# A change to a kernel

A Trainium2 kernel in raw Bass. Each change is traced through the code before it is run; then its result is given, and at the end why.

## The inputs

From the reference program:

~~~python
kernel_name = 'mk_macaron_d1_jaxref_r8_0c67c9'
_drawn_inputs = setup_inputs
def setup_inputs(seed: int=0):
    np.random.seed(seed)
    _w = jnp.asarray
    def _L0_attn_setup():
        import jax, jax.numpy as jnp
        import numpy as np
        BATCH, L, DM, N, R = (2, 256, 128, 16, 64)
        DT_MIN, DT_MAX = (0.001, 0.1)
        key = jax.random.key(seed)
        ks = jax.random.split(key, 6)
        x = jax.random.normal(ks[0], (BATCH, L, DM), jnp.float32)
        W_in = jax.random.normal(ks[1], (DM, 2 * N), jnp.float32) / np.sqrt(DM)
        b_in = jnp.zeros((2 * N,), jnp.float32)
        W_dt1 = jax.random.normal(ks[2], (DM, R), jnp.float32) / np.sqrt(DM)
        b_dt1 = jnp.zeros((R,), jnp.float32)
        dt_std = R ** (-0.5)
        W_dt2 = jax.random.uniform(ks[3], (R, DM), jnp.float32, minval=-dt_std, maxval=dt_std)
        u = jax.random.uniform(ks[4], (DM,), jnp.float32)
        dt0 = jnp.exp(u * (np.log(DT_MAX) - np.log(DT_MIN)) + np.log(DT_MIN))
        b_dt2 = dt0 + jnp.log(-jnp.expm1(-dt0))
        A_row = -(1.0 + jnp.arange(N, dtype=jnp.float32))
        A = jnp.tile(A_row[None, None, None, :], (1, 1, DM, 1))
        D = jnp.ones((DM,), jnp.float32)
        return {'x': x, 'W_in': W_in, 'b_in': b_in, 'W_dt1': W_dt1, 'b_dt1': b_dt1, 'W_dt2': W_dt2, 'b_dt2': b_dt2, 'A': A, 'D': D}
    _L0_attn_in = _L0_attn_setup()
    def _L0_ffn_setup():
        import jax, jax.numpy as jnp
        import numpy as np
        B, T, D = (1, 128, 128)
        E, S, H = (8, 2, 512)
        key = jax.random.key(seed)
        kx, kg, k1, k2, k3 = jax.random.split(key, 5)
        X = jax.random.normal(kx, (B, T, D), jnp.float32)
        Wg = jax.random.normal(kg, (D, E), jnp.float32) * 0.02
        bg = jnp.zeros((E,), jnp.float32)
        W1 = jax.random.normal(k1, (E, D, H), jnp.float32) * 0.02
        W3 = jax.random.normal(k3, (E, D, H), jnp.float32) * 0.02
        W2 = jax.random.normal(k2, (E, H, D), jnp.float32) * 0.02
        return {'X': X, 'Wg': Wg, 'bg': bg, 'W1': W1, 'W2': W2, 'W3': W3}
    _L0_ffn_in = _L0_ffn_setup()
    _d = {'L0_attn_x': _L0_attn_in['x'], 'L0_attn_W_in': _L0_attn_in['W_in'], 'L0_attn_b_in': _L0_attn_in['b_in'], 'L0_attn_W_dt1': _L0_attn_in['W_dt1'], 'L0_attn_b_dt1': _L0_attn_in['b_dt1'], 'L0_attn_W_dt2': _L0_attn_in['W_dt2'], 'L0_attn_b_dt2': _L0_attn_in['b_dt2'], 'L0_attn_A': _L0_attn_in['A'], 'L0_attn_D': _L0_attn_in['D'], 'L0_ffn_Wg': _L0_ffn_in['Wg'], 'L0_ffn_bg': _L0_ffn_in['bg'], 'L0_ffn_W1': _L0_ffn_in['W1'], 'L0_ffn_W2': _L0_ffn_in['W2'], 'L0_ffn_W3': _L0_ffn_in['W3']}
    _x0 = _d['L0_attn_x']
    _d['L0_attn_x'] = jax.random.normal(jax.random.fold_in(jax.random.key(seed), 1), (4, 1024, 128), dtype=_x0.dtype)
    del _x0
    return _d
def setup_inputs(seed=0):
    import zlib
    import numpy as np
    out = dict(_drawn_inputs(seed))
    spreads = {'L0_attn_b_in': (0.0, 0.8),
     'L0_attn_b_dt1': (0.0, 2.0),
     'L0_attn_D': (1.0, 0.2),
     'L0_ffn_bg': (0.0, 0.8)}
    factors = {'L0_ffn_Wg': 8.0, 'L0_ffn_W1': 8.0, 'L0_ffn_W2': 8.0, 'L0_ffn_W3': 8.0}
    for name, (base, spread) in spreads.items():
        noise = np.random.default_rng([zlib.crc32(name.encode()), seed]).standard_normal(out[name].shape)
        drawn = base * np.exp(spread * noise) if base else spread * noise
        out[name] = jnp.asarray(drawn.astype(out[name].dtype))
    for name, factor in factors.items():
        out[name] = (out[name] * factor).astype(out[name].dtype)
    return out
~~~

## The kernel

This version passes the check below. Parts that the changes do not touch are left out, as marked.

~~~python
import concourse.bass as bass
from concourse import mybir
from contextlib import ExitStack
F32 = mybir.dt.float32
I32 = mybir.dt.int32
BF16 = mybir.dt.bfloat16
F32R = mybir.dt.float32r
ALU = mybir.AluOpType
ACT = mybir.ActivationFunctionType
AX = mybir.AxisListType
P = 128
D = 128
SEQS, L = 4, 1024
T = SEQS * L
NT = T // P
TS = L // P
N = 16
R = 64
E, H = 8, 512
HC = H // P
S = 2
KT = S * T // P + E
BANK = 512
QN = T // BANK
EPS = 1e-5
BIG = 3.0e38
TINY = 1e-30
DT_MIN, DT_MAX = 1e-7, 1e6
def linker(dve, W):
    def link(ins):
        W["own_steps"] += 1
        ins.then_inc(W["own_step"], 1)
        dve.wait_ge(W["own_step"], W["own_steps"])
    return link
def macaron(nc, x, W_in, b_in, W_dt1, b_dt1, W_dt2, b_dt2, A, Dp, Wg, bg, W1, W2, W3, out):
    xw_dram = nc.dram_tensor("xw_dram", (S * T, D), F32).ap()
    y_dram = nc.dram_tensor("y_dram", (S * T + KT * P, D), F32).ap()
    with ExitStack() as whole:
        def sb(name, shape, dt=F32):
            return whole.enter_context(nc.sbuf_tensor(name, shape, dt))
        X = sb("X", [P, NT, D])
        XN = sb("XN", [P, NT, D])
        XT = sb("XT", [D, T])
        W1h, W1l = sb("W1h", [D, E * H], F32R), sb("W1l", [D, E * H], F32R)
        W3h, W3l = sb("W3h", [D, E * H], F32R), sb("W3l", [D, E * H], F32R)
        W2s = sb("W2s", [P, E * HC * D])
        ident = sb("ident", [P, P])
        ones = sb("ones", [P, P])
        before = sb("before", [P, P])
# ... lines 50 to 55 stand in the diff
        W_dt2s = sb("W_dt2s", [R, D])
        b_dt2c = sb("b_dt2c", [D, 1])
        As = sb("As", [D, N])
        Dc = sb("Dc", [D, 1])
        Ahalf = sb("Ahalf", [D, N])
        Ainv = sb("Ainv", [D, N])
        ids = sb("ids", [P, S, NT])
        rev = sb("rev", [P, E])
        iotaR = sb("iotaR", [P, P])
        iotaK = sb("iotaK", [P, KT])
# ... lines 66 to 71 stand in the diff
        w2_came = whole.enter_context(nc.semaphore("w2_came"))
        pick_made = whole.enter_context(nc.semaphore("pick_made"))
        own_step = whole.enter_context(nc.semaphore("own_step"))
        own_steps = 0
        W = dict(locals())
        for layer in range(2):
            with ExitStack() as ffn:
                def tb(name, shape, dt=F32):
                    return ffn.enter_context(nc.sbuf_tensor(f"{name}_{layer}", shape, dt))
                W["rowG"] = tb("rowG", [P, KT], I32)
                W["rowY"] = tb("rowY", [P, KT], I32)
                W["expertW"] = tb("expertW", [P, KT], I32)
                with nc.psum_tensor(f"psL_{layer}", [P, BANK], F32) as psL:
                    W["psL"] = psL
                    if layer == 0:
                        with nc.sbuf_tensor("W1raw", [D, E * H], F32) as W1raw, \
                                nc.sbuf_tensor("W3raw", [D, E * H], F32) as W3raw:
                            W["W1raw"], W["W3raw"] = W1raw, W3raw
                            load_and_constants(nc, W)
                            normalise(nc, W, "n0", loads=True, combines=False, scanned=False, gate=True)
                    else:
                        normalise(nc, W, "n1", loads=False, combines=False, scanned=True, gate=True)
                    route(nc, W, layer)
                experts(nc, W, layer)
            if layer == 0:
                normalise(nc, W, "nm", loads=False, combines=True, scanned=False, gate=False)
                with nc.sbuf_tensor("DT", [D, T], F32) as DT, nc.sbuf_tensor("Btok", [P, NT, N], F32) as Btok, \
                        nc.sbuf_tensor("BC3", [3 * 2 * N, T], BF16) as BC3:
                    W["DT"], W["Btok"], W["BC3"] = DT, Btok, BC3
                    steps(nc, W)
                    scan(nc, W)
        combine(nc, W)
# ... lines 104 to 109 stand in the diff
             (W["As"], W["A"].rearrange("a b d n -> (a b d) n")),
             (W["Dc"], W["Dp"].rearrange("(r a) -> r a", a=1))]
    W["small_all"] = 16 * len(small)
    with ExitStack() as c:
        made = c.enter_context(nc.semaphore("made"))
        block = c.enter_context(nc.Block())
        @block.sync
        def _(sp):
            for b in range(SEQS):
                sp.dma_start(W["X"][:, b * TS:(b + 1) * TS, :],
                             W["x"][b].rearrange("(i p) d -> p i d", p=P)).then_inc(W["came"][b], 16)
            for dst, src in small:
                sp.dma_start(dst[:, :], src).then_inc(W["small_came"], 16)
            for raw, src, came in ((W["W1raw"], W["W1"], W["w13_came"][0]), (W["W3raw"], W["W3"], W["w13_came"][1])):
                sp.dma_start(raw[:, :].rearrange("d (e h) -> d e h", e=E),
                             src.rearrange("e d h -> d e h")).then_inc(came, 16)
            sp.dma_start(W["W2s"][:, :].rearrange("p (e c d) -> p e c d", e=E, c=HC),
                         W["W2"].rearrange("e (c p) d -> p e c d", p=P)).then_inc(W["w2_came"], 16)
        @block.gpsimd
        def _(pool):
            nc.gpsimd.memset(W["ident"][:, :], 0.0).then_inc(made, 1)
            nc.gpsimd.memset(W["before"][:, :], 1.0).then_inc(made, 1)
            nc.gpsimd.memset(W["ones"][:, :], 1.0)
            pool.wait_ge(made, 2)
            nc.gpsimd.affine_select(out=W["ident"][:, :], in_=W["ident"][:, :], compare_op=ALU.not_equal,
                                    fill=1.0, base=0, pattern=[[-1, P]], channel_multiplier=1)
            nc.gpsimd.affine_select(out=W["before"][:, :], in_=W["before"][:, :], compare_op=ALU.is_gt,
                                    fill=0.0, base=0, pattern=[[1, P]], channel_multiplier=-1)
            nc.gpsimd.iota(W["ids"][:, :, :], pattern=[[T, S], [P, NT]], base=1, channel_multiplier=1,
                           allow_small_or_imprecise_dtypes=True)
            nc.gpsimd.iota(W["rev"][:, :], pattern=[[-1, E]], base=E, channel_multiplier=0,
                           allow_small_or_imprecise_dtypes=True)
            nc.gpsimd.iota(W["iotaR"][:, :], pattern=[[1, P]], base=0, channel_multiplier=0,
                           allow_small_or_imprecise_dtypes=True)
            nc.gpsimd.iota(W["iotaK"][:, :], pattern=[[1, KT]], base=0, channel_multiplier=0,
                           allow_small_or_imprecise_dtypes=True)
            nc.gpsimd.iota(W["padrow"][:, :], pattern=[[P, KT]], base=S * T + 1, channel_multiplier=1,
                           allow_small_or_imprecise_dtypes=True)
# ... lines 148 to 152 left out
def normalise(nc, W, tag, loads, combines, scanned, gate):
    per = BANK // P
    X, XN, XT, ident = W["X"], W["XN"], W["XT"], W["ident"]
    with ExitStack() as c:
        tb = lambda n, shape: c.enter_context(nc.sbuf_tensor(f"{n}_{tag}", shape, F32))
# ... lines 158 to 163 left out
        psT = [c.enter_context(nc.psum_tensor(f"psT{j}_{tag}", [P, BANK], F32)) for j in range(4)]
        sem = lambda n: c.enter_context(nc.semaphore(f"{n}_{tag}"))
        unit_ready, meaned, squared, var_ready, sd_ready, xn_ready, turned, copied = map(
            sem, "unit_ready meaned squared var_ready sd_ready xn_ready turned copied".split())
        adds = combines or scanned
        psV = [c.enter_context(nc.psum_tensor(f"psV{j}_{tag}", [P, BANK], F32)) for j in range(3)] if adds else None
        brought, added = (sem("brought"), sem("added")) if adds else (None, None)
        block = c.enter_context(nc.Block())
        parts = [(W["W1raw"], W["W1h"], W["W1l"]), (W["W3raw"], W["W3h"], W["W3l"])] if loads else []
        high_made = sem("high_made") if loads else None
        def seq(t, b):
            return t[:, TS * b:TS * (b + 1), :]
        if combines:
            @block.sync
            def _(sp):
                load_outputs(sp, W, ya)
        if loads:
            @block.gpsimd
            def _(pool):
                raw, high, low = parts[0]
                for e in range(E):
                    at = slice(e * H, (e + 1) * H)
                    pool.wait_ge(high_made, e + 1)
                    nc.gpsimd.tensor_tensor(low[:, at], raw[:, at], high[:, at], ALU.subtract)
        @block.vector
        def _(dve):
# ... lines 190 to 192 left out
            for b in range(SEQS + 1):
                if b < SEQS:
# ... lines 195 to 197 left out
                    if adds:
                        for q in (2 * b, 2 * b + 1):
                            at = X[:, q * per:(q + 1) * per, :]
                            more = psV[q % 3][:, :].rearrange("p (i d) -> p i d", d=D)
                            dve.wait_ge(brought, q + 1)
                            v.scalar_tensor_tensor(at, more, 0.5 if combines else 1.0, at, ALU.mult,
                                                   ALU.add).then_inc(added, 1)
                        dve.wait_ge(added, 2 * b + 2)
                    link(v.reduce_sum(less[:, cols], seq(X, b), axis=AX.X))
                    v.tensor_scalar(less[:, cols], less[:, cols], -1.0 / D, None, ALU.mult).then_inc(meaned, 1)
                if b >= 1:
                    cols = slice(TS * (b - 1), TS * b)
                    dve.wait_ge(squared, NT // SEQS * b)
                    v.tensor_scalar(rstd[:, cols], ssq[:, cols], 1.0 / D, EPS, ALU.mult, ALU.add).then_inc(var_ready, 1)
                    dve.wait_ge(sd_ready, b)
                    link(v.reciprocal(rstd[:, cols], rstd[:, cols]))
                    for i in range(TS * (b - 1), TS * b):
                        v.tensor_scalar(XN[:, i, :], X[:, i, :], less[:, i:i + 1], rstd[:, i:i + 1], ALU.add,
                                        ALU.mult).then_inc(xn_ready, 1)
            if loads:
                raw, high, low = parts[1]
                for e in range(E):
                    at = slice(e * H, (e + 1) * H)
                    dve.wait_ge(high_made, E + e + 1)
                    v.tensor_tensor(low[:, at], raw[:, at], high[:, at], ALU.subtract)
        @block.scalar
        def _(act):
            def copy_turned(q):
                act.wait_ge(turned, q + 1)
                nc.scalar.activation(XT[:, q * BANK:(q + 1) * BANK], psT[q % 4][:, :],
                                     ACT.Copy).then_inc(copied, 1)
            def take_high(m):
                raw, high, _low = parts[m]
                act.wait_ge(W["w13_came"][m], 16)
                for e in range(E):
                    at = slice(e * H, (e + 1) * H)
                    nc.scalar.activation(high[:, at], raw[:, at], ACT.Copy).then_inc(high_made, 1)
            act.wait_ge(unit_ready, 1)
            nc.scalar.activation(unit[:, :], unit[:, :], ACT.Sqrt)
            for b in range(SEQS + 1):
# ... lines 238 to 241 left out
                if b < SEQS:
                    act.wait_ge(meaned, b + 1)
                    for i in range(TS * b, TS * (b + 1)):
                        nc.scalar.activation(sq[:, i, :], X[:, i, :], ACT.Square, bias=less[:, i:i + 1],
# ... lines 246 to 254 left out
        def _(pe):
            def bring(q):
                if q >= 3:
                    pe.wait_ge(added, q - 2)
                if combines:
                    pe.wait_ge(W["came"][q // 2], 16 + 16 * S)
                    for s in range(S):
                        last = nc.tensor.matmul(psV[q % 3][:, :], ident[:, :],
                                                ya[:, s, q * per:(q + 1) * per, :].rearrange("p i d -> p (i d)"),
                                                start=(s == 0), stop=(s == S - 1))
                else:
                    for i in range(q * per, (q + 1) * per):
                        last = nc.tensor.transpose(psV[q % 3][:, i % per * P:(i % per + 1) * P],
                                                   XT[:, i * P:(i + 1) * P], ident[:, :])
                last.then_inc(brought, 1)
            def gates(q):
                pe.wait_ge(copied, q + 1)
                for i in range(q * per, (q + 1) * per):
                    nc.tensor.matmul(W["psL"][:, i * E:(i + 1) * E], XT[:, i * P:(i + 1) * P], W["Wgs"][:, :],
# ... lines 274 to 280 left out
            for b in range(SEQS):
                for q in (2 * b, 2 * b + 1):
                    pe.wait_ge(xn_ready, per * (q + 1))
                    if q >= 4:
                        pe.wait_ge(copied, q - 3)
                    for j in range(per):
                        last = nc.tensor.transpose(psT[q % 4][:, j * P:(j + 1) * P], XN[:, q * per + j, :],
                                                   ident[:, :])
                    last.then_inc(turned, 1)
                if adds:
                    for q in range(AHEAD + 2 * b, min(AHEAD + 2 * b + 2, QN)):
# ... lines 292 to 295 left out
            if gate:
                gates(QN - 2)
                gates(QN - 1)
def load_outputs(sp, W, ya):
    rows = W["y_dram"][0:S * T, :].rearrange("(s i p) d -> p s i d", s=S, p=P)
    for b in range(SEQS):
        for s in range(S):
            at = slice(TS * b, TS * (b + 1))
            sp.dma_start(ya[:, s, at, :], rows[:, s, at, :]).then_inc(W["came"][b], 16)
def add_outputs(nc, dve, link, W, ya, b):
    at = slice(TS * b, TS * (b + 1))
    X = W["X"]
    dve.wait_ge(W["came"][b], 16 + 16 * S * 2)
    link(nc.vector.tensor_tensor(ya[:, 0, at, :], ya[:, 0, at, :], ya[:, 1, at, :], ALU.add))
    link(nc.vector.scalar_tensor_tensor(X[:, at, :], ya[:, 0, at, :], 0.5, X[:, at, :], ALU.mult, ALU.add))
def route(nc, W, layer):
# ... lines 312 to 314 left out
    with ExitStack() as c:
        tb = lambda n, shape, dt=F32: c.enter_context(nc.sbuf_tensor(f"{n}_{layer}", shape, dt))
# ... lines 317 to 340 left out
        psA = c.enter_context(nc.psum_tensor(f"psA_{layer}", [P, BANK], F32))
        psB = c.enter_context(nc.psum_tensor(f"psB_{layer}", [P, BANK], F32))
        psR = c.enter_context(nc.psum_tensor(f"psR_{layer}", [P, BANK], F32))
        sem = lambda n: c.enter_context(nc.semaphore(f"{n}_{layer}"))
        gap, expd, w_ready, xw_ready, xw_stored, chosen_ready, ranked, tile_hot, hot, used = map(
            sem, "gap expd w_ready xw_ready xw_stored chosen_ready ranked tile_hot hot used".split())
        block = c.enter_context(nc.Block())
        @block.tensor
        def _(pe):
            pe.wait_ge(chosen_ready, 1)
            flat = chosen[:, :, :].rearrange("p e i -> p (e i)")
            nc.tensor.matmul(psA[:, 0:E * NT], W["before"][:, :], flat, start=True, stop=True)
            nc.tensor.matmul(psB[:, 0:E * NT], W["ones"][:, :], flat, start=True, stop=True).then_inc(ranked, 1)
            for ch in range(NCH):
                pe.wait_ge(hot, ch + 1)
                for j in range(CH):
                    last = nc.tensor.matmul(psR[:, 0:KT], ohR[:, ch % 2, j, :], ohK[:, ch % 2, j, :],
                                            start=(ch == 0 and j == 0), stop=(ch == NCH - 1 and j == CH - 1))
                last.then_inc(used, 1)
        @block.scalar
        def _(act):
# ... lines 362 to 364 left out
            for s in range(S):
                for i in range(NT):
                    nc.scalar.activation(xw[:, s, i, :], XN[:, i, :], ACT.Copy,
                                         scale=w[:, s, i:i + 1]).then_inc(xw_ready, 1)
        @block.sync
        def _(sp):
            rows = W["xw_dram"].rearrange("(s i p) d -> p s i d", s=S, p=P)
            for s in range(S):
                for b in range(SEQS):
                    at = slice(TS * b, TS * (b + 1))
                    sp.wait_ge(xw_ready, s * NT + TS * (b + 1))
                    sp.dma_start(rows[:, s, at, :], xw[:, s, at, :]).then_inc(xw_stored, 16)
            sp.wait_ge(xw_stored, 16 * S * SEQS)
        if layer == 0:
            @block.gpsimd
            def _(pool):
                nc.gpsimd.memset(W["pick"][:, :, :], 0.0).then_inc(W["pick_made"], 1)
                for g in range(3):
                    pool.wait_ge(W["pick_made"], 1 + g)
                    rows = W["pick"][g * 2 * N:(g + 1) * 2 * N, :, :]
                    nc.gpsimd.affine_select(out=rows, in_=rows, compare_op=ALU.not_equal, fill=1.0, base=0,
                                            pattern=[[-1, 2 * N], [0, P]],
                                            channel_multiplier=1).then_inc(W["pick_made"], 1)
        @block.vector
        def _(dve):
            link = linker(dve, W)
            v = nc.vector
            def over_e(t):
                return t.unsqueeze(2).to_broadcast([P, NT, E])
            revB = rev[:, :].unsqueeze(1).to_broadcast([P, NT, E])
            if layer == 0:
                dve.wait_ge(W["small_came"], W["small_all"])
            link(v.tensor_tensor(lg[:, :, :], psL[:, 0:NT * E].rearrange("p (i e) -> p i e", e=E),
                                 W["bgB"][:, :].unsqueeze(1).to_broadcast([P, NT, E]), ALU.add))
            for s in range(S):
# ... lines 400 to 404 left out
                if s == 0:
                    link(v.scalar_tensor_tensor(lg[:, :, :], oh[0][:, :, :], -BIG, lg[:, :, :],
                                                ALU.mult, ALU.add))
            v.tensor_tensor(chosen[:, :, :].rearrange("p e i -> p i e"), oh[0][:, :, :], oh[1][:, :, :],
                            ALU.add).then_inc(chosen_ready, 1)
            v.tensor_tensor(m[1][:, :], m[1][:, :], m[0][:, :], ALU.subtract).then_inc(gap, 1)
            dve.wait_ge(expd, 1)
            link(v.tensor_scalar(mq[:, :], m[1][:, :], 1.0, None, ALU.add))
# ... lines 413 to 417 left out
            link(v.tensor_tensor_scan(flat(inc), flat(W["notfirst"]), flat(tot), 0.0, ALU.mult, ALU.add))
            link(v.tensor_tensor(flat(pos), flat(inc), flat(tot), ALU.subtract))
            link(v.tensor_tensor(flat(pos), flat(pos), psA[:, 0:E * NT], ALU.add))
            link(v.tensor_scalar(cnt[:, :], inc[:, :, NT - 1], float(P - 1), None, ALU.add))
            link(v.tensor_single_scalar(cnt[:, :], cnt[:, :], 7, ALU.arith_shift_right))
            link(v.tensor_copy(tiles[:, :], cnt[:, :]))
            link(v.tensor_tensor_scan(tend[:, :], W["ones"][:, 0:E], tiles[:, :], 0.0, ALU.mult, ALU.add))
            link(v.tensor_tensor(toff[:, :], tend[:, :], tiles[:, :], ALU.subtract))
            link(v.tensor_scalar(toff[:, :], toff[:, :], float(P), None, ALU.mult))
            link(v.tensor_tensor(pos[:, :, :], pos[:, :, :],
                                 toff[:, :].unsqueeze(2).to_broadcast([P, E, NT]), ALU.add))
# ... lines 429 to 435 left out
            link(v.scalar_tensor_tensor(pr[:, :, :], pk[:, :, :], -float(P), ppos[:, :, :], ALU.mult, ALU.add))
            for ch in range(NCH):
# ... lines 438 to 440 left out
                col = lambda t: t[:, s, i0:i0 + CH].unsqueeze(2)
                iK = W["iotaK"][:, :].unsqueeze(1).to_broadcast([P, CH, KT])
                o = ohK[:, ch % 2, :, :]
                v.tensor_tensor(o, iK, col(pk).to_broadcast([P, CH, KT]), ALU.is_equal).then_inc(tile_hot, 1)
                v.tensor_tensor(ohR[:, ch % 2, :, :], W["iotaR"][:, :].unsqueeze(1).to_broadcast([P, CH, P]),
                                col(pr).to_broadcast([P, CH, P]), ALU.is_equal)
                dve.wait_ge(tile_hot, ch + 1)
                v.tensor_tensor(o, o, col(ids).to_broadcast([P, CH, KT]), ALU.mult).then_inc(hot, 1)
            link(v.tensor_tensor(past[:, :, :], W["iotaK"][:, :].unsqueeze(2).to_broadcast([P, KT, E]),
                                 tend[:, :].unsqueeze(1).to_broadcast([P, KT, E]), ALU.is_ge))
# ... lines 451 to 454 left out
            link(v.scalar_tensor_tensor(W["rowY"][:, :], psR[:, 0:KT], -1.0, vrow[:, :], ALU.add, ALU.add))
            link(v.tensor_single_scalar(W["rowG"][:, :], W["rowY"][:, :], S * T - 1, ALU.bitwise_and))
def experts(nc, W, layer):
# ... lines 458 to 460 left out
    XCOLS = NT // (2 * J)
    X, XN = W["X"], W["XN"]
    rowG, rowY, expertW = W["rowG"], W["rowY"], W["expertW"]
    with ExitStack() as c:
        tb = lambda n, shape, dt=F32: c.enter_context(nc.sbuf_tensor(f"{n}_{layer}", shape, dt))
        ps = lambda n: c.enter_context(nc.psum_tensor(f"{n}_{layer}", [P, BANK], F32))
        sem = lambda n: c.enter_context(nc.semaphore(f"{n}_{layer}"))
# ... lines 468 to 481 left out
        gathered = [sem(f"gathered{j}") for j in range(J)]
        scattered = [sem(f"scattered{j}") for j in range(J)]
        gcol, ycol, x_turned, x_high, x_low, up_g, up_u, silu_ready, hid_ready, h_turned, h_copied, \
            y_ready, y_copied = map(sem, ("gcol ycol x_turned x_high x_low up_g up_u silu_ready hid_ready "
                                          "h_turned h_copied y_ready y_copied").split())
        block = c.enter_context(nc.Block())
# ... lines 488 to 526 left out
        def _(dve):
            def rest_x(k, j):
                wait(dve, x_high, k, 0)
                wait(dve, up_u, k, 2)
                nc.vector.tensor_tensor(xTl[j % 2][:, :], psX[:, 0:P], xTh[j % 2][:, :],
                                        ALU.subtract).then_inc(x_low, 1)
# ... lines 533 to 545 left out
            for k in range(2 * J):
# ... lines 547 to 550 left out
                at = slice(k * XCOLS, (k + 1) * XCOLS)
                nc.vector.scalar_tensor_tensor(X[:, at, :], XN[:, at, :], 0.5, X[:, at, :], ALU.mult, ALU.add)
# ... lines 553 to 565 left out
        def _(act):
            def copy_x(k, j):
                wait(act, x_turned, k, 0)
                wait(act, up_u, k, 2)
                nc.scalar.activation(xTh[j % 2][:, :], psX[:, 0:P], ACT.Copy).then_inc(x_high, 1)
# ... lines 571 to 574 left out
            def copy_h(k, j):
                wait(act, h_turned, k, 0)
                wait(act, y_ready, k, 2)
                nc.scalar.activation(hT[j % 2][:, :], psH[:, :], ACT.Copy).then_inc(h_copied, 1)
# ... lines 579 to 594 left out
        def _(pe):
            def turn_x(k, j, turn):
                pe.wait_ge(gathered[j], turn * 16 + 16)
                wait(pe, x_low, k, 1)
                nc.tensor.transpose(psX[:, 0:P], xg[j][:, :], W["ident"][:, :]).then_inc(x_turned, 1)
            def expert(k):
                return pe.value_load(expertW[0:1, bass.ds(k, 1)], min_val=0, max_val=E - 1)
            def up(k, j, e):
# ... lines 603 to 605 left out
                at = bass.ds(e * H, H)
                high, low, g, u = xTh[j % 2][:, :], xTl[j % 2][:, :], psG[j % 2][:, :], psU[j % 2][:, :]
                nc.tensor.matmul(g, high, W["W1h"][:, at], start=True, stop=False)
                nc.tensor.matmul(g, high, W["W1l"][:, at], start=False, stop=False)
                nc.tensor.matmul(u, high, W["W3h"][:, at], start=True, stop=False)
                nc.tensor.matmul(u, high, W["W3l"][:, at], start=False, stop=False)
                wait(pe, x_low, k, 0)
                nc.tensor.matmul(g, low, W["W1h"][:, at], start=False, stop=True).then_inc(up_g, 1)
                nc.tensor.matmul(u, low, W["W3h"][:, at], start=False, stop=True).then_inc(up_u, 1)
            def turn_h(k, j):
                wait(pe, hid_ready, k, 0)
                wait(pe, h_copied, k, 1)
                for q in range(HC):
                    last = nc.tensor.transpose(psH[:, q * P:(q + 1) * P], hid[j % 2][:, q * P:(q + 1) * P],
                                               W["ident"][:, :])
                last.then_inc(h_turned, 1)
            def down(k, j, e):
                wait(pe, h_copied, k, 0)
                wait(pe, y_copied, k, 2)
                for q in range(HC):
                    last = nc.tensor.matmul(psY[j % 2][:, 0:D], hT[j % 2][:, q * P:(q + 1) * P],
                                            W["W2s"][:, bass.ds(e * (HC * D) + q * D, D)],
                                            start=(q == 0), stop=(q == HC - 1))
                last.then_inc(y_ready, 1)
            def steps_of(tiles, turn):
                e = {0: expert(tiles[0][0])}
                for at, (k, j) in enumerate(tiles):
                    inside = not isinstance(k, int)
                    if inside or k < KT:
                        up(k, j, e[at])
                    if inside or k + AHEAD < KT:
                        turn_x(k + AHEAD, (j + AHEAD) % J, turn + (j + AHEAD) // J)
                    if at + 1 < len(tiles) and (inside or k + 1 < KT):
                        e[at + 1] = expert(tiles[at + 1][0])
                    if inside or 1 <= k <= KT:
                        turn_h(k - 1, j + 1)
                    if inside or k >= LAG:
                        down(k - LAG, j, e[at - LAG] if at >= LAG else expert(k - LAG))
            if layer == 0:
                pe.wait_ge(W["w2_came"], 16)
            turn_x(0, 0, 0)
            turn_x(1, 1, 0)
            steps_of([(k, k) for k in range(J)], 0)
            with pe.Fori(1, KT // J - 1) as turn:
                steps_of([(turn * J + j, j) for j in range(J)], turn)
            steps_of([(k, k - (KT - J)) for k in range(KT - J, KT + LAG)], KT // J - 1)
def combine(nc, W):
    X = W["X"]
    with ExitStack() as c:
        ya = c.enter_context(nc.sbuf_tensor("ya", [P, S, NT, D], F32))
        sem = lambda n: c.enter_context(nc.semaphore(n))
        sent = sem("sent")
        block = c.enter_context(nc.Block())
        W["summed_from"] = W["own_steps"]
        @block.vector
        def _(dve):
            link = linker(dve, W)
            for b in range(SEQS):
                add_outputs(nc, dve, link, W, ya, b)
        @block.sync
        def _(sp):
            load_outputs(sp, W, ya)
            res = W["out"].rearrange("b (i p) d -> p (b i) d", p=P)
            for b in range(SEQS):
                at = slice(TS * b, TS * (b + 1))
                sp.wait_ge(W["own_step"], W["summed_from"] + 2 * (b + 1))
                sp.dma_start(res[:, at, :], X[:, at, :]).then_inc(sent, 16)
            sp.wait_ge(sent, 16 * SEQS)
# ... lines 674 to 736 stand in the diff
                    act.wait_ge(low, q + 1)
                    if q >= 2:
# ... lines 739 to 806 stand in the diff
                    dve.wait_ge(ln_ready, q + 1)
                    v.tensor_tensor(cut(DT, q), cut(DT, q), cut(u, q), ALU.add).then_inc(added, 1)
                if q >= 1:
                    dve.wait_ge(added, q)
                    v.tensor_scalar(cut(DT, q - 1), cut(DT, q - 1), DT_MIN, DT_MAX, ALU.max, ALU.min)
def scan(nc, W):
    XT, DT, BC3 = W["XT"], W["DT"], W["BC3"]
    UN = T // BANK
    RING = 4
    PIECES = L // BANK
    BX_DVE = (7,)
    BX_TURN = (1, 5, 9, 13)
    BX_ACT = [n for n in range(N) if n not in BX_DVE]
    BX_POOL = [n for n in BX_ACT if n not in BX_TURN]
    PT = BANK // P
    with ExitStack() as c:
        tb = lambda n, shape, dt=F32: c.enter_context(nc.sbuf_tensor(n, shape, dt))
        ps = lambda n: c.enter_context(nc.psum_tensor(n, [P, BANK], F32))
        sem = lambda n: c.enter_context(nc.semaphore(n))
        pick, passed = W["pick"], W["passed"]
        th = [tb(f"th{j}", [D, BANK]) for j in range(RING)]
        bsb = [tb(f"bsb{j}", [D, BANK]) for j in range(2)]
        xb = tb("xb", [P, BANK])
        bxs = [tb(f"bxs{j}", [D, BANK]) for j in range(RING)]
        drv = [tb(f"drv{j}", [D, BANK]) for j in range(2)]
        h = [tb(f"h{j}", [D, BANK]) for j in range(2)]
        hc = [tb(f"hc{j}", [D, BANK]) for j in range(RING)]
        start = tb("start", [D, PIECES, N])
        abar = [ps(f"abar{j}") for j in range(RING)]
        psB, psY = ps("psBs"), ps("psYs")
        psC = [ps(f"psCs{j}") for j in range(2)]
        start_clear, b_there, b_kept, c_there, c_used, decayed, halved, h_kept, driven, bx_pool, bx_dve, xb_there, expm1_there, \
            recurred, c_summed, y_taken = map(
                sem, ("start_clear b_there b_kept c_there c_used decayed halved h_kept driven bx_pool "
                      "bx_dve xb_there expm1_there recurred c_summed y_taken").split())
        block = c.enter_context(nc.Block())
        def walk(*ops):
            def piece(u):
                for n in range(N):
                    for lead, op in ops:
                        du, dn = divmod(n + lead, N)
# ... lines 848 to 850 left out
        def run(eng, *ops):
# ... lines 852 to 860 left out
            for n in range(4):
                for lead, op in ops:
                    if n + lead < 0:
                        op(UN - 1, N + n + lead)
        def wait(eng, sem_, u, n, back=0, states=range(N)):
            du, dn = divmod(n - back, N)
# ... lines 867 to 878 left out
        def cols(t, u):
            return t[:, bass.ds(u * BANK, BANK)]
        @block.tensor
        def _(pe):
            def spread_b(u, n):
                if (n - 1) % N in BX_DVE:
# ... lines 885 to 887 left out
                if n in BX_TURN:
                    wait(pe, xb_there, u, n, 0, BX_TURN)
                    for i in range(PT):
                        last = nc.tensor.transpose(psB[:, i * P:(i + 1) * P], xb[:, i * P:(i + 1) * P],
                                                   W["ident"][:, :])
                    last.then_inc(b_there, 1)
                    return
                nc.tensor.matmul(psB[:, :], pick[:, n, :], cols(BC3, u), start=True, stop=True).then_inc(b_there, 1)
            def spread_c(u, n):
                wait(pe, c_used, u, n, 2)
                nc.tensor.matmul(psC[n % 2][:, :], pick[:, N + n, :], cols(BC3, u), start=True,
                                 stop=True).then_inc(c_there, 1)
            def sum_c(u, n):
# ... lines 901 to 903 left out
                nc.tensor.matmul(psY[:, :], W["ident"][:, :], hc[n % RING][:, :], start=(n == 0),
                                 stop=(n == N - 1)).then_inc(c_summed, 1)
            run(pe, (5, spread_b), (-2, sum_c), (1, spread_c))
        @block.scalar
        def _(act):
            def keep_h(u, n):
                wait(act, recurred, u, n)
                nc.scalar.activation(start[:, 1, n:n + 1], h[n % 2][:, BANK - 1:BANK], ACT.Copy).then_inc(h_kept, 1)
            def decay(u, n):
# ... lines 913 to 915 left out
                nc.scalar.activation(abar[n % RING][:, :], cols(DT, u), ACT.Exp,
                                     scale=W["As"][:, n:n + 1]).then_inc(decayed, 1)
                nc.scalar.activation(th[n % RING][:, :], cols(DT, u), ACT.Tanh,
                                     scale=W["Ahalf"][:, n:n + 1]).then_inc(halved, 1)
            def keep_b(u, n):
# ... lines 921 to 923 left out
                if n in BX_TURN:
                    wait(act, driven, u, n, RING)
                    nc.scalar.activation(bxs[n % RING][:, :], psB[:, :], ACT.Copy).then_inc(b_kept, 1)
                    return
                wait(act, bx_pool, u, n, 2, BX_POOL)
                nc.scalar.activation(bsb[n % 2][:, :], psB[:, :], ACT.Copy).then_inc(b_kept, 1)
            def rows_bx(u, n):
# ... lines 931 to 934 left out
                for i in range(PT):
                    at = bass.ds(u * PT + i, 1)
                    last = nc.scalar.activation(xb[:, i * P:(i + 1) * P],
                                                W["XN"][:, at, :].rearrange("p i d -> p (i d)"), ACT.Copy,
                                                scale=W["Btok"][:, at, n:n + 1].rearrange("p i n -> p (i n)"))
                last.then_inc(xb_there, 1)
            run(act, (-1, keep_h), (3, decay), (4, keep_b), (6, rows_bx))
        @block.gpsimd
        def _(pool):
# ... lines 944 to 949 left out
            def bx(u, n):
# ... lines 951 to 955 left out
                nc.gpsimd.tensor_tensor(bxs[n % RING][:, :], bsb[n % 2][:, :], cols(XT, u),
# ... lines 957 to 959 left out
        def _(dve):
            v = nc.vector
            def expm1(u, n):
                wait(dve, decayed, u, n)
                wait(dve, halved, u, n)
                v.scalar_tensor_tensor(th[n % RING][:, :], abar[n % RING][:, :], 1.0, th[n % RING][:, :], ALU.add,
                                       ALU.mult).then_inc(expm1_there, 1)
            def bx(u, n):
# ... lines 968 to 971 left out
                v.tensor_tensor(bxs[n % RING][:, :], psB[:, :], cols(XT, u), ALU.mult).then_inc(bx_dve, 1)
            def recur(u, n):
# ... lines 974 to 976 left out
                v.tensor_tensor_scan(h[n % 2][:, :], abar[n % RING][:, :], drv[n % 2][:, :],
                                     starts(u, n), ALU.mult, ALU.add).then_inc(recurred, 1)
# ... lines 979 to 988 left out
            def take_y(u, n):
                if n == N - 1:
                    wait(dve, c_summed, u, n)
                    v.scalar_tensor_tensor(cols(XT, u), cols(XT, u), W["Dc"][:, :], psY[:, :], ALU.mult,
                                           ALU.add).then_inc(y_taken, 1)
# ... lines 994 to 1013 left out
~~~

## The check

Each version is built for the chip and then run in the instruction-level simulator with its race detector on. The run must end, and the outputs must be finite and agree with the reference within bounds. A version can fail by a data race, a semaphore race, a deadlock, NaN or inf, wrong values, a read of memory that it has not written, or a refusal by the build. The simulator fills memory that was never written with NaN and refuses most reads of bytes that still belong to an earlier tile.

## Change 1, to the kernel above

~~~diff
--- before.py
+++ after.py
@@ -50,6 +50,7 @@
         Wgs = sb("Wgs", [D, E])
         bgB = sb("bgB", [P, E])
         W_ins = sb("W_ins", [D, 2 * N])
+        b_inc = sb("b_inc", [2 * N, 1])
         pick = sb("pick", [3 * 2 * N, 2 * N, P], BF16)
         W_dt1s = sb("W_dt1s", [D, R])
         b_dt1c = sb("b_dt1c", [R, 1])
@@ -66,6 +67,7 @@
         padrow = sb("padrow", [P, KT])
         notfirst = sb("notfirst", [P, E, NT])
         came = [whole.enter_context(nc.semaphore(f"came{b}")) for b in range(SEQS)]
+        bc_packed = [whole.enter_context(nc.semaphore(f"bc_packed{j}")) for j in range(3)]
         passed = whole.enter_context(nc.semaphore("passed"))
         small_came = whole.enter_context(nc.semaphore("small_came"))
         w13_came = [whole.enter_context(nc.semaphore(f"w{m}_came")) for m in (1, 3)]
@@ -104,6 +106,7 @@
 def load_and_constants(nc, W):
     small = [(W["Wgs"], W["Wg"]), (W["bgB"], W["bg"].partition_broadcast(P)),
              (W["W_ins"], W["W_in"]),
+             (W["b_inc"], W["b_in"].rearrange("(r a) -> r a", a=1)),
              (W["W_dt1s"], W["W_dt1"]), (W["W_dt2s"], W["W_dt2"]),
              (W["b_dt1c"], W["b_dt1"].rearrange("(r a) -> r a", a=1)),
              (W["b_dt2c"], W["b_dt2"].rearrange("(r a) -> r a", a=1)),
@@ -674,63 +677,84 @@
 def steps(nc, W):
     XT, DT, BC3 = W["XT"], W["DT"], W["BC3"]
     C = 2 * N
-    RB = 4
+    RB = 3
+    per = BANK // P
     with ExitStack() as c:
         tb = lambda n, shape: c.enter_context(nc.sbuf_tensor(n, shape, F32))
         ps = lambda n: c.enter_context(nc.psum_tensor(n, [P, BANK], F32))
         sem = lambda n: c.enter_context(nc.semaphore(n))
-        W_in3 = tb("W_in3", [D, 3, C])
-        b_in3 = tb("b_in3", [3 * C, 1])
         rT = [tb(f"rT{j}", [R, BANK]) for j in range(2)]
-        bc = [tb(f"bc{j}", [3 * C, BANK]) for j in range(RB)]
+        bc = [tb(f"bc{j}", [C, BANK]) for j in range(RB)]
+        packed = tb("packed", [SEQS * C, L])
+        parts = [c.enter_context(nc.sbuf_tensor(f"part{j}", [SEQS * C, L], BF16)) for j in range(3)]
         u = tb("u", [D, T])
-        lost = [tb(f"lost{j}", [D, BANK]) for j in range(4)]
+        lost = [tb(f"lost{j}", [D, BANK]) for j in range(2)]
         psBt = ps("psBt")
         psr = [ps(f"psr{j}") for j in range(2)]
         psz = [ps(f"psz{j}") for j in range(2)]
         psbc = [ps(f"psbc{j}") for j in range(2)]
-        b3_loaded, w3_ready, low, low_c, bc_done, bc_taken, z_done, abs_ready, relu_ready, u_ready, ln_ready, \
-            lead_ready, rest_ready, mid_ready, last_ready, g_ready, lost_ready, base_ready, added, b_turned = map(
-                sem, ("b3_loaded w3_ready low low_c bc_done bc_taken z_done abs_ready relu_ready u_ready ln_ready "
-                      "lead_ready rest_ready mid_ready last_ready g_ready lost_ready base_ready added b_turned").split())
+        low, low_c, bc_done, bc_taken, z_done, abs_ready, relu_ready, u_ready, ln_ready, \
+            part_ready, rest_ready, parts_stored, g_ready, lost_ready, base_ready, added, b_turned = map(
+                sem, ("low low_c bc_done bc_taken z_done abs_ready relu_ready u_ready ln_ready "
+                      "part_ready rest_ready parts_stored g_ready lost_ready base_ready added b_turned").split())
         block = c.enter_context(nc.Block())
         cut = lambda t, q: t[:, q * BANK:(q + 1) * BANK]
+        bc_packed = W["bc_packed"]
         @block.sync
         def _(sp):
-            for g in range(3):
-                sp.dma_start(b_in3[g * C:(g + 1) * C, :],
-                             W["b_in"].rearrange("(c a) -> c a", a=1)).then_inc(b3_loaded, 16)
+            for q in range(QN):
+                b, half = q // 2, q % 2
+                sp.wait_ge(bc_taken, q + 1)
+                sp.dma_start(packed[b * C:(b + 1) * C, half * BANK:(half + 1) * BANK],
+                             bc[q % RB][:, :]).then_inc(bc_packed[q % RB], 16)
+            for j in range(3):
+                sp.wait_ge(part_ready, j + 1)
+                for b in range(SEQS):
+                    sp.dma_start(BC3[(2 - j) * C:(3 - j) * C, b * L:(b + 1) * L],
+                                 parts[j][b * C:(b + 1) * C, :]).then_inc(parts_stored, 16)
+            sp.wait_ge(parts_stored, 16 * 3 * SEQS)
         @block.tensor
         def _(pe):
+            def project_bc(q):
+                if q >= 2:
+                    pe.wait_ge(bc_taken, q - 1)
+                nc.tensor.matmul(psbc[q % 2][0:C, :], W["W_ins"][:, :], cut(XT, q), start=True,
+                                 stop=True).then_inc(bc_done, 1)
+            def turn_b(q):
+                pe.wait_ge(bc_taken, q + 1)
+                for i in range(per):
+                    at = (q * per + i) * N
+                    last = nc.tensor.transpose(psBt[:, at:at + N], bc[q % RB][0:N, i * P:(i + 1) * P],
+                                               W["ident"][0:N, 0:N])
+                last.then_inc(b_turned, 1)
             for q in range(QN + 1):
                 if q < QN:
                     if q >= 2:
                         pe.wait_ge(low_c, q - 1)
                     nc.tensor.matmul(psr[q % 2][0:R, :], W["W_dt1s"][:, :], cut(XT, q), start=True,
                                      stop=True).then_inc(low, 1)
-                    if q == 0:
-                        pe.wait_ge(w3_ready, 1)
-                    if q >= 2:
-                        pe.wait_ge(bc_taken, q - 1)
-                    nc.tensor.matmul(psbc[q % 2][0:3 * C, :], W_in3[:, :, :].rearrange("d g c -> d (g c)"),
-                                     cut(XT, q), start=True, stop=True).then_inc(bc_done, 1)
+                if 2 * q < QN:
+                    project_bc(2 * q)
+                    project_bc(2 * q + 1)
                 if q >= 1:
                     z = q - 1
+                    if 2 * z < QN:
+                        turn_b(2 * z)
+                        turn_b(2 * z + 1)
                     pe.wait_ge(low_c, z + 1)
                     if z >= 2:
                         pe.wait_ge(relu_ready, z - 1)
                     nc.tensor.matmul(psz[z % 2][:, :], W["W_dt2s"][:, :], rT[z % 2][:, :],
                                      start=True, stop=True).then_inc(z_done, 1)
-                    pe.wait_ge(bc_taken, z + 1)
-                    per = BANK // P
-                    for i in range(per):
-                        at = (z * per + i) * N
-                        last = nc.tensor.transpose(psBt[:, at:at + N], bc[z % RB][0:N, i * P:(i + 1) * P],
-                                                   W["ident"][0:N, 0:N])
-                    last.then_inc(b_turned, 1)
         @block.scalar
         def _(act):
-            act.wait_ge(b3_loaded, 48)
+            def take_bc(q):
+                act.wait_ge(bc_done, q + 1)
+                if q >= RB:
+                    act.wait_ge(bc_packed[q % RB], 16 * (q // RB))
+                    act.wait_ge(b_turned, q - RB + 1)
+                nc.scalar.activation(bc[q % RB][:, :], psbc[q % 2][0:C, :], ACT.Identity,
+                                     bias=W["b_inc"][:, :]).then_inc(bc_taken, 1)
             for q in range(QN + 1):
                 z = q - 1
                 if q < QN:
@@ -739,68 +763,62 @@
                         act.wait_ge(z_done, q - 1)
                     nc.scalar.activation(rT[q % 2][:, :], psr[q % 2][0:R, :], ACT.Identity,
                                          bias=W["b_dt1c"][:, :]).then_inc(low_c, 1)
+                if 2 * q < QN:
+                    take_bc(2 * q)
+                    take_bc(2 * q + 1)
                 if q >= 1:
                     act.wait_ge(z_done, z + 1)
                     nc.scalar.activation(cut(u, z), psz[z % 2][:, :], ACT.Abs,
                                          bias=W["b_dt2c"][:, :]).then_inc(abs_ready, 1)
-                if q < QN:
-                    act.wait_ge(bc_done, q + 1)
-                    if q >= RB:
-                        act.wait_ge(last_ready, q - RB + 1)
-                    nc.scalar.activation(bc[q % RB][:, :], psbc[q % 2][0:3 * C, :], ACT.Identity,
-                                         bias=b_in3[:, :]).then_inc(bc_taken, 1)
-                if q >= 1:
                     act.wait_ge(abs_ready, z + 1)
                     nc.scalar.activation(cut(u, z), cut(u, z), ACT.Exp, scale=-1.0).then_inc(u_ready, 1)
+            act.wait_ge(b_turned, QN)
+            nc.scalar.activation(W["Btok"][:, :, :].rearrange("p i n -> p (i n)"), psBt[:, :], ACT.Copy)
             for q in range(QN):
                 act.wait_ge(lost_ready, q + 1)
                 nc.scalar.activation(cut(u, q), cut(u, q), ACT.Ln, bias=1.0).then_inc(ln_ready, 1)
-            act.wait_ge(b_turned, QN)
-            nc.scalar.activation(W["Btok"][:, :, :].rearrange("p i n -> p (i n)"), psBt[:, :], ACT.Copy)
         @block.gpsimd
         def _(pool):
-            for q in range(QN + 3):
-                if q < QN:
-                    pool.wait_ge(lead_ready, q + 1)
-                    pool.wait_ge(b_turned, q + 1)
-                    b = bc[q % RB]
-                    nc.gpsimd.tensor_tensor(b[0:2 * C, :], b[0:2 * C, :], cut(BC3, q)[0:2 * C, :],
-                                            ALU.subtract).then_inc(rest_ready, 1)
-                if 1 <= q <= QN:
-                    pool.wait_ge(mid_ready, q)
-                    b, last = bc[(q - 1) % RB], cut(BC3, q - 1)[0:C, :]
-                    nc.gpsimd.tensor_tensor(last, b[0:C, :], last, ALU.subtract).then_inc(last_ready, 1)
-                if q >= 3:
-                    z = q - 3
-                    pool.wait_ge(g_ready, z + 1)
-                    nc.gpsimd.tensor_tensor(lost[z % 4][:, :], cut(u, z), lost[z % 4][:, :], ALU.subtract).then_inc(lost_ready, 1)
+            def rest(j):
+                pool.wait_ge(part_ready, j + 1)
+                nc.gpsimd.tensor_tensor(packed[:, :], packed[:, :], parts[j][:, :],
+                                        ALU.subtract).then_inc(rest_ready, 1)
+            for z in range(QN):
+                if z in (4, 6):
+                    rest(z // 2 - 2)
+                pool.wait_ge(g_ready, z + 1)
+                nc.gpsimd.tensor_tensor(lost[z % 2][:, :], cut(u, z), lost[z % 2][:, :],
+                                        ALU.subtract).then_inc(lost_ready, 1)
         @block.vector
         def _(dve):
             v = nc.vector
             v.tensor_scalar(W["Ahalf"][:, :], W["As"][:, :], 0.5, None, ALU.mult)
             v.reciprocal(W["Ainv"][:, :], W["As"][:, :])
-            v.tensor_copy(W_in3[:, :, :], W["W_ins"][:, :].unsqueeze(1).to_broadcast([D, 3, C])).then_inc(w3_ready, 1)
-            for q in range(QN + 4):
-                if q < QN:
-                    dve.wait_ge(bc_taken, q + 1)
-                    v.tensor_copy(cut(BC3, q)[0:3 * C, :], bc[q % RB][:, :]).then_inc(lead_ready, 1)
-                if 1 <= q <= QN:
+            def part(j):
+                if j == 0:
+                    for k in range(RB):
+                        dve.wait_ge(bc_packed[k], 16 * len(range(k, QN, RB)))
+                else:
+                    dve.wait_ge(rest_ready, j)
+                v.tensor_copy(parts[j][:, :], packed[:, :]).then_inc(part_ready, 1)
+            for q in range(1, QN + 3):
+                if q <= QN:
                     z = q - 1
                     dve.wait_ge(abs_ready, z + 1)
                     v.tensor_scalar(cut(DT, z), psz[z % 2][:, :], W["b_dt2c"][:, :], 0.0, ALU.add,
                                     ALU.max).then_inc(relu_ready, 1)
-                    dve.wait_ge(rest_ready, q)
-                    v.tensor_copy(cut(BC3, z)[0:2 * C, :], bc[z % RB][0:2 * C, :]).then_inc(mid_ready, 1)
                 if 2 <= q <= QN + 1:
                     z = q - 2
                     dve.wait_ge(u_ready, z + 1)
-                    if z >= 4:
-                        dve.wait_ge(base_ready, z - 3)
-                    v.tensor_scalar(lost[z % 4][:, :], cut(u, z), 1.0, -1.0, ALU.add, ALU.add).then_inc(g_ready, 1)
-                if q >= 4:
-                    z = q - 4
+                    if z >= 2:
+                        dve.wait_ge(base_ready, z - 1)
+                    v.tensor_scalar(lost[z % 2][:, :], cut(u, z), 1.0, -1.0, ALU.add, ALU.add).then_inc(g_ready, 1)
+                if q >= 3:
+                    z = q - 3
                     dve.wait_ge(lost_ready, z + 1)
-                    v.tensor_tensor(cut(DT, z), cut(DT, z), lost[z % 4][:, :], ALU.add).then_inc(base_ready, 1)
+                    v.tensor_tensor(cut(DT, z), cut(DT, z), lost[z % 2][:, :], ALU.add).then_inc(base_ready, 1)
+                if q in (5, 7, 9):
+                    part((q - 5) // 2)
             for q in range(QN + 1):
                 if q < QN:
                     dve.wait_ge(base_ready, q + 1)
~~~

### Trace

**1. Hunks in order.**
- `b_inc` [32,1] F32 is added to the whole-kernel SBUF; `bc_packed` adds three whole-kernel semaphores.
- `small` gains the `b_inc` load.
- `steps`, allocation: `RB` 4→3, `bc` [96,512]→[32,512], new `packed` [128,1024] F32, three `parts` [128,1024] BF16, `lost` 4→2; `W_in3` and `b_in3` go, with `b3_loaded`, `w3_ready`, `lead_ready`, `mid_ready`, `last_ready`.
- sync: 8 DMAs `bc`→`packed`, then 12 DMAs `parts`→`BC3`.
- tensor: `project_bc` and `turn_b` run in pairs over `psbc` and `psBt`.
- scalar: `take_bc` in pairs; the `Btok` copy moves before the Ln loop.
- gpsimd: two `rest` subtractions placed among the `lost` subtractions.
- vector: `part(j)` after q = 5, 7, 9; the `lost` ring has period 2.

**2. `b_inc`: who writes it, and who orders its read?** `W = dict(locals())` follows both new names, so `W["b_inc"]` and `W["bc_packed"]` exist. `small` has 10 entries, and `small_all = 16 * len(small)` becomes 160 by itself. The only printed wait, in `route`, uses `W["small_all"]`. Partial waits in the omitted lines of `normalise` are not visible. The read in `steps` comes blocks later, after the DVE wait for 160 in layer 0's `route`. The load `"(r a) -> r a"` matches 32 DRAM floats to [32,1]. As a bias for a [32,512] output on partitions 0–31, it has the right height.

**3. Space.** Whole-kernel bytes per partition:
- X, XN, XT: 49152; four weight halves: 65536; `W2s`: 16384.
- Three square constants: 1536; `Wgs` and `bgB`: 64; `W_ins`: 128; `pick`: 8192.
- `W_dt1s` 256, `W_dt2s` 512, the two dt biases 8, `As`/`Ahalf`/`Ainv` 192, `Dc` 4.
- `ids` 256, `rev` 32, `iotaR` 512, `iotaK` and `padrow` 576, `notfirst` 1024, `b_inc` 4.

The sum is 144368. DT 16384, Btok 2048 and BC3 8192 bring it to 170992. In `steps`: rT 4096, bc 6144, packed 4096, parts 6144, u 16384, lost 4096, which is 40960. The total is 211952. The Trainium skill's SBUF page gives about 208 KiB usable on trn2, about 212,800 bytes. That leaves about 850 bytes, and rounding up the few 4-byte tensors costs little. The peak fits, narrowly. PSUM takes 1+2+2+2 = 7 banks, as before.

**4. Can PE and ACT lock in the paired order?**
- q=0: PE projects 0 and 1; ACT takes 0 and 1.
- q=1: PE projects 2 (`bc_taken` ≥1) and 3 (≥2), then turns 0 and 1. ACT takes 2; `take_bc(3)` needs `bc_done` 4, `bc_packed[0]` 16 and `b_turned` 1, and `turn_b(0)` needs only `bc_taken` 1.
- q=2: projects 4 (≥3) and 5 (≥4), turns 2 and 3. ACT takes 4 (`b_turned` ≥2); `take_bc(5)` needs `b_turned` ≥3, met by `turn_b(2)`, which follows project 5 and needs nothing from take 4 or 5.
- q=3: projects 6 (≥5) and 7 (≥6), turns 4 and 5. `take_bc(6)` needs `b_turned` 4, already sent; `take_bc(7)` needs 5, from `turn_b(4)`, which waits on `bc_taken` 5.
- q=4: turns 6 and 7, so `b_turned` reaches 8.

`low_c` and `z_done` are produced before their later consumers: at q=2 ACT wants `z_done` 1, which PE sends at the end of its q=1. No cycle appears.

**5. The `bc` and `psbc` rings.** `bc[0]` is rewritten at q=3 and 6. The DMA reader is closed by `act.wait_ge(bc_packed[q % RB], 16 * (q // RB))`: 16, then 32. The PE reader is closed by `b_turned` ≥ q−2, which is exactly `turn_b(q-3)`. `psbc[q%2]` is rewritten only after `bc_taken` q−1, the reading of q−2.

**6. Do two DMAs share a semaphore in flight?** The DMA page warns that two in-flight transfers on one semaphore can mix their partial increments. DMA 3 on `bc_packed[0]` waits for `bc_taken` 4, and `take_bc(3)` already waited for DMA 0's full 16. Hence one transfer is in flight per semaphore, and each threshold has one set of increments. `parts_stored` is shared by twelve, but its only wait is the full `16 * 3 * SEQS` = 192.

**7. Is `packed` whole before `part(0)`?** q=0 fills rows 0–31, columns 0–511; q=7 fills rows 96–127, columns 512–1023; all eight blocks are distinct. DVE waits 48, 48 and 32 for indices {0,3,6}, {1,4,7}, {2,5}. All 8 transfers are covered.

**8. The residual chain.** `part(0)` gives `part_ready` 1; `rest(0)` rewrites `packed` and gives `rest_ready` 1; `part(1)` waits for it; `rest(1)` waits for `part_ready` 2; `part(2)` waits for `rest_ready` 2. Every read after write and write after read has a wait, including Pool's own two in-place passes. All operands are in SBUF, with matching 128 × 1024 shapes, so Pool may touch them. No `parts[j]` is written twice, so the SP transfers need only `part_ready`.

**9. Can Pool and DVE lock?** Pool does z=0..3, `rest(0)`, z=4,5, `rest(1)`, z=6,7.
- DVE at q=5 needs `lost_ready` 3, then sends part 0, whose inputs end with ACT's q=3.
- q=6 needs `lost_ready` 4, before `rest(0)`. q=7 needs 5, after `rest(0)`, whose part is already out; then part 1 waits for `rest_ready` 1.
- q=8 needs 6, before `rest(1)`. q=9 needs 7, after it, with part 1 out; then part 2. q=10 finishes z=7.

The order closes.

**10. Two `lost` slots enough?** At q=4, g for z=2 writes `lost[0]` after `base_ready` 1, which is the add of z=0, done at q=3. At q=9, z=7 writes slot 1 after `base_ready` 6, the add of z=5. In the same trip z=6's add uses slot 0. The DT add also follows relu through g, `g_ready` and `lost_ready`; VectorE is strict FIFO on the PSUM page, and g of z starts a trip after relu of z. `u` is overwritten by Ln only after `lost_ready`, which covers DVE's g and Pool's read.

**11. PSUM sharing.** Abs (ACT) and relu (DVE) both read `psz[z%2]`; relu waits for `abs_ready`, and PE reuses the bank after `relu_ready` z−1. `psBt` is read by ACT after `b_turned` 8 only, so no PE write meets it. Transposes pack different columns of that bank and accumulate nothing.

**12. Values and layout.** Formerly rows 64–95 of BC3 held the leading part, 32–63 the middle, 0–31 the last. Now j=0 goes to `(2-j)*C` = 64, j=1 to 32, j=2 to 0. Column b·1024 + half·512 equals q·512. All 96 rows and 4096 columns are stored, and SP waits for them before the block ends. Both ends of these DMAs are BF16, so no cast is asked of SP's queue.

**13. Weighing.** No ordering, capacity or value fault was found. The thinnest place is the SBUF margin of about 850 bytes. The riskiest new access is ACT's reuse of `bc[q % RB]` while SP and PE read it, closed by the `bc_packed` and `b_turned` waits in `take_bc`. The forecast is a pass.

Verdict before the run: it passes the check (chance of passing: 88 in 100).

### Result

The version passed the check.

## Why change 1 passed

A near version failed with a semaphore race:

~~~text
SemaphoreRace: Activation (I-3777) waits for semaphore $175 bc_packed >= 16, which can be met by SP (I-3639) (incremented it to 16) and also by SP (I-3643) (incremented it to 48): on hardware the wait may pass after either.
~~~

From that version to this one (the hunks that bear on the fault; 3 others are left out):

~~~diff
--- before.py
+++ after.py
@@ -67,4 +68,5 @@
         notfirst = sb("notfirst", [P, E, NT])
         came = [whole.enter_context(nc.semaphore(f"came{b}")) for b in range(SEQS)]
+        bc_packed = [whole.enter_context(nc.semaphore(f"bc_packed{j}")) for j in range(3)]
         passed = whole.enter_context(nc.semaphore("passed"))
         small_came = whole.enter_context(nc.semaphore("small_came"))
@@ -692,18 +694,18 @@
         psz = [ps(f"psz{j}") for j in range(2)]
         psbc = [ps(f"psbc{j}") for j in range(2)]
-        b_loaded, low, low_c, bc_done, bc_taken, bc_packed, z_done, abs_ready, relu_ready, u_ready, ln_ready, \
+        low, low_c, bc_done, bc_taken, z_done, abs_ready, relu_ready, u_ready, ln_ready, \
             part_ready, rest_ready, parts_stored, g_ready, lost_ready, base_ready, added, b_turned = map(
-                sem, ("b_loaded low low_c bc_done bc_taken bc_packed z_done abs_ready relu_ready u_ready ln_ready "
+                sem, ("low low_c bc_done bc_taken z_done abs_ready relu_ready u_ready ln_ready "
                       "part_ready rest_ready parts_stored g_ready lost_ready base_ready added b_turned").split())
         block = c.enter_context(nc.Block())
         cut = lambda t, q: t[:, q * BANK:(q + 1) * BANK]
+        bc_packed = W["bc_packed"]
         @block.sync
         def _(sp):
-            sp.dma_start(b_inc[:, :], W["b_in"].rearrange("(c a) -> c a", a=1)).then_inc(b_loaded, 16)
             for q in range(QN):
                 b, half = q // 2, q % 2
                 sp.wait_ge(bc_taken, q + 1)
                 sp.dma_start(packed[b * C:(b + 1) * C, half * BANK:(half + 1) * BANK],
-                             bc[q % RB][:, :]).then_inc(bc_packed, 16)
+                             bc[q % RB][:, :]).then_inc(bc_packed[q % RB], 16)
             for j in range(3):
                 sp.wait_ge(part_ready, j + 1)
@@ -750,9 +752,8 @@
                 act.wait_ge(bc_done, q + 1)
                 if q >= RB:
-                    act.wait_ge(bc_packed, 16 * (q - RB + 1))
+                    act.wait_ge(bc_packed[q % RB], 16 * (q // RB))
                     act.wait_ge(b_turned, q - RB + 1)
                 nc.scalar.activation(bc[q % RB][:, :], psbc[q % 2][0:C, :], ACT.Identity,
-                                     bias=b_inc[:, :]).then_inc(bc_taken, 1)
-            act.wait_ge(b_loaded, 16)
+                                     bias=W["b_inc"][:, :]).then_inc(bc_taken, 1)
             for q in range(QN + 1):
                 z = q - 1
@@ -796,5 +797,6 @@
             def part(j):
                 if j == 0:
-                    dve.wait_ge(bc_packed, 16 * QN)
+                    for k in range(RB):
+                        dve.wait_ge(bc_packed[k], 16 * len(range(k, QN, RB)))
                 else:
                     dve.wait_ge(rest_ready, j)
~~~

The change could most easily have broken at the reuse of the three-slot `bc` ring, where ACT must know that one particular DMA out of the slot has landed. The line that holds it is `act.wait_ge(bc_packed[q % RB], 16 * (q // RB))`, together with the increment on `bc_packed[q % RB]`.

In this version, DMA 3 on semaphore 0 waits for `bc_taken` 4. That increment comes from `take_bc(3)`, which has already waited for DMA 0's full 16. So each semaphore has one transfer in flight, and each threshold has one possible source.

The near version put all eight transfers on one `bc_packed` and waited for `16 * (q - RB + 1)`. The message's wait for 16 is the one at q = 3. SP may by then have issued transfers 0, 1 and 2, since they need only `bc_taken` 1, 2 and 3. The two named increments, to 16 and to 48, are likely those of transfers 0 and 2. ACT could then overwrite `bc[0]` while it is still being read.

The deciding rule stands in the message and in the Trainium skill's DMA page, which asks for one semaphore per in-flight slot because transfers complete without order. Harm from the near version on a chip is not run.

The trace in hindsight. The forecast was right. Step 6 decided it: one transfer in flight per `bc_packed` semaphore, shown by DMA 3 waiting for `bc_taken` 4 after `take_bc(3)` had waited for DMA 0's 16. Step 5 supplied the thresholds 16 and 32, and step 7 the final 48, 48 and 32 over eight transfers.

The recount agrees: 144368, 170992, 40960 and 211952 bytes, leaving about 850. The `b_turned` thresholds of step 4 and the Pool and DVE order of step 9 also hold.

The pass settles the thin space margin, by the build, and the lock questions, in the simulator. Step 2 left the omitted waits in `normalise` open, and the pass shows that they did not break the check.

To carry over. When DMAs out of a ring of buffers signal slot reuse, check that the next transfer on a semaphore cannot be issued until the waiter or the issuing engine has seen the previous full 16; a semaphore per slot is one way to get there. A running count on one shared semaphore does not identify which transfer landed while several are in flight.
